# A change to a kernel

A Trainium2 kernel in raw Bass. Each change is traced through the code before it is run; then its result is given, and at the end why.

## The inputs

From the reference program:

~~~python
kernel_name = 'mk_decoder_preln_d2_seqx_r4_066f32'
~~~

The reference program's inputs, by name, type and shape:

~~~text
x: float32 [2, 512, 256]
ctx_1024: float32 [2, 1024, 256]
mask_Bx1x1xS2_if1: int32 [2, 1, 1, 1024]
L0_attn_norm_w: float32 [256]
L0_attn_r_w1: float32 [32, 256]
L0_attn_r_b1: float32 [32]
L0_attn_r_w2: float32 [3, 32]
L0_attn_r_b2: float32 [3]
L0_attn_in_proj_w: float32 [1160, 256]
L0_attn_conv_w: float32 [640, 4]
L0_attn_conv_b: float32 [640]
L0_attn_dt_bias: float32 [8]
L0_attn_A_log: float32 [8]
L0_attn_D_param: float32 [8]
L0_attn_gnorm_w: float32 [512]
L0_attn_out_proj_w: float32 [256, 512]
L0_xattn_wq: float32 [256, 256]
L0_xattn_bq: float32 [256]
L0_xattn_wk: float32 [256, 256]
L0_xattn_bk: float32 [256]
L0_xattn_wv: float32 [256, 256]
L0_xattn_bv: float32 [256]
L0_xattn_wo: float32 [256, 256]
L0_xattn_bo: float32 [256]
L0_ffn_w_router: float32 [256, 8]
L0_ffn_b_router: float32 [8]
L0_ffn_w1: float32 [8, 256, 512]
L0_ffn_b1: float32 [8, 512]
L0_ffn_w2: float32 [8, 512, 256]
L0_ffn_b2: float32 [8, 256]
L1_attn_proj_q: float32 [8, 256, 128]
L1_attn_proj_k: float32 [256, 128]
L1_attn_proj_v: float32 [256, 128]
L1_attn_proj_o: float32 [8, 256, 128]
L1_xattn_Wq: float32 [256, 256]
L1_xattn_Wkv: float32 [32, 256]
L1_xattn_Wc: float32 [256, 256]
L1_ffn_Wr: float32 [8, 256]
L1_ffn_W1: float32 [8, 256, 1024]
L1_ffn_b1: float32 [8, 1024]
L1_ffn_Wo: float32 [1024, 256]
L1_ffn_bo: float32 [256]
L1_ffn_gamma: float32 [256]
L1_ffn_beta: float32 [256]
~~~

## The kernel

This version passes the check below. Parts that the changes do not touch are left out, as marked.

~~~python
from contextlib import ExitStack
import concourse.bass as bass
from concourse import mybir
ALU = mybir.AluOpType
ACT = mybir.ActivationFunctionType
AX = mybir.AxisListType
F32 = mybir.dt.float32
BF16 = mybir.dt.bfloat16
I32 = mybir.dt.int32
U32 = mybir.dt.uint32
U16 = mybir.dt.uint16
P = 128
B, S, D = 2, 512, 256
T = B * S
NT = T // P
TB = S // P
AREA = 16384
# ... lines 18 to 23 stand in the diff
    def link(self, ins):
        self.n += 1
        ins.then_inc(self.sem, 1)
        self.eng.wait_ge(self.sem, self.n)
# ... lines 28 to 37 left out
def normalise_vector(dve, src, dst, mv, rstd, rstd_ready, normed, first=0):
# ... lines 39 to 47 left out
        tiles = slice(b * TB, (b + 1) * TB)
# ... lines 49 to 53 left out
class NextStatistics:
    LN_EPS = 1e-05
    def __init__(self, sh, sem):
        self.sh = sh
        self.st6_ready, self.var_ready, self.eps_added, self.rstd_ready = (
            sem("next_" + n) for n in ("st6_ready", "var_ready", "eps_added", "rstd_ready"))
# ... lines 60 to 67 left out
    def gpsimd(self, pool, batches=range(B)):
# ... lines 69 to 78 stand in the diff
                last = pe.transpose(PS[:, KD * b + k, i * P:(i + 1) * P],
                                    XN[:, b * TB + i, k * P:(k + 1) * P], ident[:, :])
            last.then_inc(done, 1)
def spare_matmuls(pe, sh, bank, n):
    for i in range(n):
        pe.matmul(sh.PS[:, bank, :], sh.identb[:, :], sh.identb[:, :].unsqueeze(1).to_broadcast([P, TB, P]), start=True,
                  stop=True, skip_group_check=True)
class Shared:
    pass
class Area:
    def __init__(self, whole):
        self.whole, self.used = whole, 0
    def take(self, shape, dt=F32):
        words = 1
        for n in shape[1:]:
            words *= n
        words = words * mybir.dt.size(dt) // 4
        flat = self.whole[0:shape[0], self.used:self.used + words]
        self.used += words
        if dt != F32:
            flat = flat.bitcast(dt)
        names = "abcd"[:len(shape) - 1]
        return flat.rearrange(f"p ({' '.join(names)}) -> p {' '.join(names)}", **dict(zip(names, shape[1:])))
class ExpertWeights:
    EXP = 8
    def __init__(self, nc, ctx, sh, A, layer):
        self.first = layer == 0
        self.pre = "e_" if self.first else "g_"
        self.F = 512 if self.first else 1024
        self.KF = self.F // P
        area = Area(sh.area)
        self.W1 = area.take([P, KD, self.EXP * self.F])
        self.W2 = area.take([P, self.KF, self.EXP * D]) if self.first else None
        self.A = A
        self.loaded = ctx.enter_context(nc.semaphore(self.pre + "weights_loaded"))
        self.loads = (2 if self.first else 1) * self.EXP
# ... lines 115 to 123 left out
class StageSemaphores:
    def __init__(self, nc):
        self.nc, self.held = nc, []
    def enter_context(self, semaphore):
        handle = semaphore.__enter__()
        self.held.append((semaphore, handle))
        return handle
    def clear(self):
        nums = sorted(h.num for _, h in self.held)
        starts = [n for n in nums if n - 1 not in nums]
        ends = [n + 1 for n in nums if n + 1 not in nums]
        for lo, hi in zip(starts, ends):
            self.nc.all_engine_barrier(sems_to_clear=range(lo, hi))
        self.release()
    def release(self):
        for semaphore, _ in self.held:
            semaphore.__exit__(None, None, None)
def mamba_stage(nc, ctx, sh, A):
    HEADS, HD, DI, DS, TAPS = 8, 64, 512, 64, 4
# ... lines 143 to 149 left out
    PS, X, XN, XT, ident, identb = sh.PS, sh.X, sh.XN, sh.XT, sh.ident, sh.identb
    stage = ExitStack()
    mhalf = sh.mhalf
    def sb(name, shape, dt=F32):
        return stage.enter_context(nc.sbuf_tensor("m_" + name, shape, dt))
    def sem(name):
        return ctx.enter_context(nc.semaphore("m_" + name))
    area, early = Area(sh.area), Area(sh.early)
    XC = [early.take([P, B, PAD + S]) for n in range(2)]
    CV = [early.take([P, B, S]) for n in range(2)]
    w_in = early.take([P, KD, 2 * DI + 2 * DS + HEADS])
# ... lines 161 to 168 left out
    tri, ones = sb("tri", [P, P]), sb("ones", [P, P])
# ... lines 170 to 178 left out
    lg, mxl, pr, psm = sb("lg", [P, B, 3]), sb("mxl", [P, B]), sb("pr", [P, B, 3]), sb("psm", [P, B])
    pmam = sb("pmam", [P, B])
    dtf, dtb = sb("dtf", [HEADS, T]), sb("dtb", [HEADS, 1])
    ab, sp, dt, dA, La, R1, wend, expLa, dec, dw = (
        sb(n, [P, NT, HEADS]) for n in ("ab", "sp", "dt", "dA", "La", "R1", "wend", "expLa", "dec", "dw"))
# ... lines 184 to 195 left out
    small_in, w_in_in, w_out_in, sel_in = (sem(n) for n in ("small_in", "w_in_in", "w_out_in", "sel_in"))
    set_done, var_ready, eps_added, rstd_ready, normed = (
        sem(n) for n in ("set_done", "var_ready", "eps_added", "rstd_ready", "normed"))
    xT_done, xT_ready, masks_made = sem("xT_done"), sem("xT_ready"), sem("masks_made")
    hid_mm, hid_ready, hidB_ready, lg_mm, lg_ready, pr_exp, pr_ready = (
        sem(n) for n in ("hid_mm", "hid_ready", "hidB_ready", "lg_mm", "lg_ready", "pr_exp", "pr_ready"))
    dt_mm, dt_taken, dtT_mm, sp_ready, negA_ready, dA_ready = (
        sem(n) for n in ("dt_mm", "dt_taken", "dtT_mm", "sp_ready", "negA_ready", "dA_ready"))
    nwc_in, dev_ready = sem("nwc_in"), sem("dev_ready")
    la_mm, wend_ready, ltok_ready, lp_mm, lp_ready, dl_ready, dec_ready, dw_ready, dr_ready = (
        sem(n) for n in ("la_mm", "wend_ready", "ltok_ready", "lp_mm", "lp_ready", "dl_ready", "dec_ready",
                         "dw_ready", "dr_ready"))
    proj_done, proj_taken, conv_ready, silu_ready = (
        sem(n) for n in ("proj_done", "proj_taken", "conv_ready", "silu_ready"))
    bg_mm, bg_ready = sem("bg_mm"), sem("bg_ready")
    xh_mm, xd_ready, xt_copied, xds_ready, xhd_ready = (
        sem(n) for n in ("xh_mm", "xd_ready", "xt_copied", "xds_ready", "xhd_ready"))
    d_mm, e_ready, w_ready, y_mm, y_ready, yg_ready = (
        sem(n) for n in ("d_mm", "e_ready", "w_ready", "y_mm", "y_ready", "yg_ready"))
    i_mm, t1_ready, t1_sum, st_mm, sd_ready, st_ready = (
        sem(n) for n in ("i_mm", "t1_ready", "t1_sum", "st_mm", "sd_ready", "st_ready"))
    sq_ready, ms_ready, rms_ready, rr_ready = (sem(n) for n in ("sq_ready", "ms_ready", "rms_ready", "rr_ready"))
    ygT_mm, ygT_ready, out_mm, out_taken = (sem(n) for n in ("ygT_mm", "ygT_ready", "out_mm", "out_taken"))
# ... lines 219 to 504 left out
            def take(n):
                what, _, m = convs[n]
                w = cwbc[:, TAPS - 1:TAPS] if what == "bc" else cwx[:, m, TAPS - 1:TAPS]
                for b in range(B):
                    j = 2 * n + b
                    act.wait_ge(proj_done, j + 1)
                    src = PS[:, 4 + j % 4, :]
                    if b == 0 and n >= 2:
                        act.wait_ge(conv_ready, n - 1)
                    if j == 0:
                        act.wait_ge(set_done, 1)
                    act.activation(XC[n % 2][:, b, PAD:PAD + S], src, ACT.Copy)
                    if n >= 2:
                        act.wait_ge(silu_ready, n - 1)
                    act.activation(CV[n % 2][:, b, :], src, ACT.Identity, scale=w).then_inc(proj_taken, 1)
# ... lines 520 to 767 left out
HEADS, HD = 16, 16
GH = 4
NG = HEADS // GH
UNITS = B * NG
VW = HD + 1
MW = 32
# ... lines 774 to 779 left out
class Attention:
    def __init__(self, nc, ctx, stage, PS, name, NK, KH, ident, identb, loads, NQ=3, NKB=3):
        def sb(n, shape, dt=F32):
            return stage.enter_context(nc.sbuf_tensor(name + n, shape, dt))
        def sem(n):
            return ctx.enter_context(nc.semaphore(name + n))
        self.PS, self.ident, self.identb, self.loads = PS, ident, identb, loads
# ... lines 787 to 790 left out
        self.E = [sb(f"E{n}", [P, GH, S]) for n in range(2)]
        self.mx = sb("mx", [P, TB, GH, 2])
        self.m = sb("m", [P, TB, GH])
# ... lines 794 to 800 stand in the diff
            sem(n) for n in ("s_done", "max_done", "m_ready", "mT_done", "q_ready",
                             "st_done", "exp_done", "av_done", "o_copied", "oT_done", "o_normed", "rc_ready"))
# ... lines 803 to 814 left out
    def tensor(self, pe, between=None, meanwhile=None, prologue=None, during=None, before_maxima=None):
        PS, KT, C = self.PS, self.KT, self.C
# ... lines 817 to 867 left out
        def step(u):
            for kt in range(KT):
# ... lines 870 to 886 left out
                if u == UNITS - 1:
                    meanwhile(pe, kt, KT)
# ... lines 889 to 896 stand in the diff
        for u in range(UNITS):
            step(u)
        values(UNITS - 1, KT - 1)
# ... lines 900 to 904 left out
    def vector(self, dve, between=None, meanwhile=None, prologue=None, during=None):
        PS, C, KT = self.PS, self.C, self.KT
# ... lines 907 to 935 left out
        def normalise(u):
            src = PS[:, 7, :].rearrange("p (t j c) -> p t j c", t=TB, j=GH)
# ... lines 938 to 947 stand in the diff
# ... lines 948 to 971 left out
    def scalar(self, act, during=None):
        PS, KT = self.PS, self.KT
# ... lines 974 to 1001 left out
        for u in range(UNITS):
# ... lines 1003 to 1019 stand in the diff
            for qt in range(TB):
                last = pe.transpose(self.sh.PS[:, k, qt * P:(qt + 1) * P],
                                    self.sh.XN[:, b * TB + qt, k * P:(k + 1) * P], self.sh.ident[:, :])
            last.then_inc(self.oT_done, 1)
# ... lines 1024 to 1038 left out
                self.project(pe, range(n * TB // 2, (n + 1) * TB // 2))
# ... lines 1040 to 1054 stand in the diff
            dve.wait_ge(self.following.rstd_ready, 1)
            for i in range(TB):
                dve.tensor_scalar(sh.XN[:, i, :], sh.X[:, i, :], sh.mv[:, i, 0:1], sh.rstd[:, i:i + 1],
                                  ALU.subtract, ALU.mult).then_inc(self.first_normed, 1)
        for i in range(b * TB, (b + 1) * TB):
            dve.wait_ge(self.out_mm, i + 1)
            dve.tensor_tensor(sh.X[:, i, :], sh.X[:, i, :], sh.PS[:, self.bank(i), 0:D],
                              ALU.add).then_inc(self.out_taken, 1)
# ... lines 1063 to 1068 stand in the diff
        self.xn_ready, self.xT_done, self.xT_ready = (
            ctx.enter_context(nc.semaphore(name + n)) for n in ("xn_ready", "xT_done", "xT_ready"))
# ... lines 1071 to 1073 left out
    def stored(self, eng, b):
        if b >= self.first:
            eng.wait_ge(self.xn_ready, b + 1 - self.first)
    def tensor(self, pe):
# ... lines 1078 to 1086 stand in the diff
    RING = (6, 5, 3, 4, 7)
    FIRST = 2
    def __init__(self, nc, ctx, sh, A):
        def sem(n):
            return ctx.enter_context(nc.semaphore("keys_" + n))
        early = Area(sh.early)
        self.PS, self.A = sh.PS, A
        self.ctxT = early.take([P, KD, B * self.NK])
        self.wq, self.wk, self.wv = (early.take([P, KD, D]) for _ in range(3))
        early.used = 2 * (B * (3 + S) + B * S) + KD * 1160
        self.mask = early.take([P, B, self.NK])
        self.bq, self.bk = early.take([P, KD]), early.take([P, KD])
        self.ktc = early.take([TAIL_ROWS, 2])
        self.maski = self.mask.bitcast(I32)
        self.mask_in, self.wk_in, self.rest_in = sem("mask_in"), sem("wk_in"), sem("rest_in")
        self.ctx_in = [sem(f"ctx_in{b}") for b in range(B)]
        self.mm, self.masked = sem("mm"), sem("masked")
    def load(self, sp):
        A, NK = self.A, self.NK
# ... lines 1106 to 1128 left out
def cross_stage(nc, ctx, sh, A):
    NK = 1024
    PS, X, XN, XT, keys = sh.PS, sh.X, sh.XN, sh.XT, sh.keys
    stage = ExitStack()
    def sb(name, shape, dt=F32):
        return stage.enter_context(nc.sbuf_tensor("c_" + name, shape, dt))
    def sem(name):
        return ctx.enter_context(nc.semaphore("c_" + name))
    area = Area(sh.area)
    KT = NK // P
    wo, bo = sb("wo", [P, KD, D]), sb("bo", [P, D])
    VB = sb("VB", [P, UNITS, KT, GH, VW])
    loads = 1 + sum(map(len, KEY_SLOTS)) + 1 + sum(map(len, QUERY_SLOTS))
    at = Attention(nc, ctx, stage, PS, "c_a", NK, GH, sh.ident, sh.identb, loads)
    at.V = VB
# ... lines 1144 to 1146 left out
    KP = [area.take([P, B, KD, NK], BF16) for _ in range(3)]
    QP = [area.take([P, KD, T], BF16) for _ in range(3)]
    F, R = ([area.take([P, BANK]) for _ in range(4)] for _ in "FR")
    FK = [at.E[1][:, n, :] for n in range(2)]
# ... lines 1151 to 1156 stand in the diff
    p0_ready, p1_ready, p2_ready, r_ready = sem("p0_ready"), sem("p1_ready"), sem("p2_ready"), sem("r_ready")
    far_r_ready, far_p2_ready, xb_ready = sem("far_r_ready"), sem("far_p2_ready"), sem("xb_ready")
# ... lines 1159 to 1181 left out
    def value_rows(t):
        b, kt = divmod(t, KT)
        return VB[:, b * NG:(b + 1) * NG, kt, :, 0:HD]
    def spread_heads(src):
        return src.rearrange("p (g h c) -> p g h c", g=NG, h=GH)
# ... lines 1187 to 1193 stand in the diff
            def tails(u):
                sp.dma_start(at.Qs[u % 3][TAIL:ROWS, :, :].rearrange("r h n -> r (h n)").bitcast(U16),
                             A["q_tail"]).then_inc(at.loaded[u % 3], 16)
                sp.wait_ge(tails_set, u // NG + 1)
                sp.dma_start(at.Ks[u % 3][TAIL:ROWS, :, :], ktail[:, u // NG, :].unsqueeze(1)
                             .to_broadcast([TAIL_ROWS, GH, NK])).then_inc(at.loaded[u % 3], 16)
            def key_part(u, p):
                b, g = divmod(u, NG)
                src = KP[p][g % 2 * 64:g % 2 * 64 + 64, b, g // 2, :]
                for slot in KEY_SLOTS[p]:
                    sp.dma_start(at.Ks[u % 3][slot * HD:(slot + 1) * HD, :, :], src).then_inc(at.loaded[u % 3], 16)
            def query_part(u, p):
                b, g = divmod(u, NG)
                src = QP[p][g % 2 * 64:g % 2 * 64 + 64, g // 2, b * S:(b + 1) * S]
# ... lines 1208 to 1223 left out
            sp.dma_start(wo[:, :, :], A["c_wo"]).then_inc(wo_in, 16)
            sp.dma_start(bo[:, :], A["c_bo"]).then_inc(wo_in, 16)
            sp.dma_start(bvc[:, :, :], A["c_bv"]).then_inc(wo_in, 16)
# ... lines 1227 to 1232 stand in the diff
        @block.gpsimd
        def _(pool):
            pool.memset(VB[:, :, :, :, HD:VW], 1.0).then_inc(v_ones, 1)
# ... lines 1236 to 1290 left out
            def prologue(dve, c):
                for n in {0: (5,), 2: (6,), 3: (7,)}.get(c, ()):
                    take_far_keys(n)
# ... lines 1294 to 1296 left out
        def _(act):
# ... lines 1298 to 1368 left out
            act.activation(bvo[:, :], bank("bo", 0)[:, 0:D], ACT.Copy).then_inc(a_taken, 1)
            def late_values(act, u, kt):
                if kt == 4 and u < UNITS // B:
# ... lines 1372 to 1377 stand in the diff
                pe.wait_ge(xn_ready, b + 1)
                for k in range(KD):
                    j = KD * b + k
                    if j >= 3:
                        pe.wait_ge(xT_ready, j - 2)
# ... lines 1383 to 1404 left out
            def make_values(t, dst):
                for k in range(KD):
                    last = pe.matmul(dst, ctxT[:, k, t * P:(t + 1) * P], wv[:, k, :], start=(k == 0), stop=(k == KD - 1),
                                     skip_group_check=True)
# ... lines 1409 to 1412 left out
            pe.wait_ge(keys.rest_in, 80)
            make_queries(0)
            transposes(1)
            make_keys(4)
# ... lines 1417 to 1423 stand in the diff
                    make_keys(5 + c)
                if 4 <= c < 8:
                    for t in range(2 * (c - 4), 2 * (c - 3)):
                        make_values(t, ring("v", t)[:, 0:D])
                if c == 8:
                    dst = ring("bo", 0)
                    pe.wait_ge(wo_in, 48)
                    for k in range(KD):
                        last = pe.matmul(dst[:, 0:D], bvc[:, k, :], wo[:, k, :], start=(k == 0), stop=(k == KD - 1))
                    last.then_inc(bo_mm, 1)
# ... lines 1434 to 1465 left out
    PS, X, XN, XT = sh.PS, sh.X, sh.XN, sh.XT
    stage = ExitStack()
    def sb(name, shape, dt=F32):
        return stage.enter_context(nc.sbuf_tensor("s_" + name, shape, dt))
    def sem(name):
        return ctx.enter_context(nc.semaphore("s_" + name))
    queries = sh.queries = FirstQueries(nc, sh.held, sem, sh, A)
    nm = Norm(nc, ctx, sh, "s_n")
    nm.xn_loaded = sh.xn_back
    following = NextStatistics(sh, sem)
    wq, wo = sb("wq", [P, H, KD, DK]), sb("wo", [P, H, D])
# ... lines 1477 to 1485 left out
    wq_in, wo_in = sem("wq_in"), sem("wo_in")
# ... lines 1487 to 1489 left out
        sem(n) for n in ("s_mm", "mx_ready", "nmx_ready", "p_ready", "rs_ready", "pn_ready", "t_mm", "pt_ready"))
# ... lines 1491 to 1674 left out
    def __init__(self, nc, ctx, A):
        def sb(n, shape):
            return ctx.enter_context(nc.sbuf_tensor("ctx_" + n, shape, F32))
        NK = A["h_ctxT"].shape[2]
        self.NKT = NK // P
        self.ctxT = sb("T", [P, KD, NK])
        self.w = sb("w", [P, KD, 2 * HD])
        self.kv = sb("kv", [P, self.NKT, 2 * HD])
        self.rows = nc.dram_tensor("ctx_rows", [NK, 2 * HD], F32, kind="Internal").ap()
        self.loaded, self.mm, self.ready, self.stored = (
            ctx.enter_context(nc.semaphore("ctx_" + n)) for n in ("loaded", "mm", "ready", "stored"))
        self.A = A
# ... lines 1687 to 1703 left out
    def __init__(self, nc, ctx, sem, sh, A):
        self.w = ctx.enter_context(nc.sbuf_tensor("hq_w", [P, KD, D], F32))
        self.QF = ctx.enter_context(nc.sbuf_tensor("hq_QF", [P, KD, T], F32))
        self.sh, self.A = sh, A
        self.w_in, self.normed, self.xT_done, self.xT_ready, self.mm, self.ready = (
            sem("hq_" + n) for n in ("w_in", "normed", "xT_done", "xT_ready", "mm", "ready"))
# ... lines 1710 to 1712 left out
        sh = self.sh
# ... lines 1714 to 1719 left out
        PS = self.sh.PS
# ... lines 1721 to 1732 left out
    def scalar(self, act):
        for k in range(KD):
            act.wait_ge(self.xT_done, k + 1)
            act.activation(self.sh.XT[:, k, 0:S], self.sh.PS[:, k, :], ACT.Copy).then_inc(self.xT_ready, 1)
        for m in range(KD):
            act.wait_ge(self.mm, m + 1)
            act.activation(self.QF[:, m, 0:S], self.sh.PS[:, 2 + m, :], ACT.Copy).then_inc(self.ready, 1)
def hard_cross_stage(nc, ctx, sh, A):
    NK = 1024
    PS, X, XN, XT = sh.PS, sh.X, sh.XN, sh.XT
    stage = ExitStack()
    def sb(name, shape, dt=F32):
        return stage.enter_context(nc.sbuf_tensor("h_" + name, shape, dt))
    def sem(name):
        return ctx.enter_context(nc.semaphore("h_" + name))
    wq, QF = sh.queries.w, sh.queries.QF
    wc = sb("wc", [P, KD, D])
# ... lines 1750 to 1752 left out
    at = Attention(nc, ctx, stage, PS, "h_a", S, 1, sh.ident, sh.identb, loads, NQ, B)
    at.V, at.value_unit, at.key_buffer = V, lambda u: u // NG, lambda u: u // NG
# ... lines 1755 to 1763 left out
    wc_in = sem("wc_in")
    xn_ready, xT_done, xT_ready = sem("xn_ready"), sem("xT_done"), sem("xT_ready")
# ... lines 1766 to 1770 left out
        sem(n) for n in ("ends_set", "ks_own", "ks_ready", "kT_mm", "k_ready", "v_ready"))
# ... lines 1772 to 1778 stand in the diff
# ... lines 1779 to 1784 left out
    with stage, nc.Block() as block:
# ... lines 1786 to 1791 stand in the diff
            def query_part(u, p):
                b, g = divmod(u, NG)
                src = QP[p][g % 2 * 64:g % 2 * 64 + 64, g // 2, b * S:(b + 1) * S]
                for slot in QUERY_SLOTS[p]:
                    sp.dma_start(at.Qs[u % NQ][slot * HD:(slot + 1) * HD, :, :], src).then_inc(at.loaded[u % NQ], 16)
# ... lines 1797 to 1871 left out
            def prologue(dve, c):
                if c < TB - 1:
                    best(TB + 1 + c)
# ... lines 1875 to 1880 left out
        def _(act):
# ... lines 1882 to 1913 left out
            def during(act, u, kt):
                if (u, kt) == (0, 2):
# ... lines 1916 to 1921 stand in the diff
                pe.wait_ge(xn_ready, TB)
                for k in range(KD):
# ... lines 1924 to 1926 left out
                    last.then_inc(xT_done, 1)
# ... lines 1928 to 1957 left out
# ... lines 1958 to 1966 stand in the diff
                if (u, kt) == (0, 1):
                    pe.wait_ge(at.q_ready, GH // 2)
                    pe.wait_ge(at.q_upper_ready, GH // 2)
# ... lines 1970 to 1982 left out
    def __init__(self, nc, ctx, stage, PS, pre, bank):
        def sb(n, shape, dt=F32):
            return stage.enter_context(nc.sbuf_tensor(pre + n, shape, dt))
        def sem(n):
            return ctx.enter_context(nc.semaphore(pre + n))
        W = self.W
        self.bank = PS[:, bank, :]
        self.const = sb("const", [P, 3 * W + 2 * P + 2 * NT + 1])
        c = Area(self.const)
        self.tri, self.iota_m = c.take([P, P]), c.take([P, P])
        self.iota, self.iotaP, self.trash = c.take([P, W]), c.take([P, W]), c.take([P, W])
        self.reverse, self.next_tile, self.rowid = c.take([P, NT]), c.take([P, NT]), c.take([P, 1])
        self.ge, self.TH = sb("ge", [P, NT, W]), sb("TH", [P, NT, W])
        self.tile1, self.r = sb("tile1", [P, NT]), sb("r", [P, NT])
        self.R = sb("R", [P, NT, P], BF16)
        self.V = sb("V", [P, NT, 2, W], BF16)
        self.d, self.src = sb("d", [P, W]), sb("src", [P, W], U32)
        self.V_ready, self.R_ready, self.mm, self.src_ready = (sem(n) for n in ("V_ready", "R_ready", "mm", "src_ready"))
# ... lines 2001 to 2006 left out
        c.link(dve.scalar_tensor_tensor(out=self.r[:, :], in0=self.tile1[:, :], scalar=-float(P), in1=slotf[:, :],
                                        op0=ALU.mult, op1=ALU.add))
# ... lines 2009 to 2029 left out
        c.link(dve.scalar_tensor_tensor(out=self.d[:, :], in0=self.bank[:, W:2 * W], scalar=float(P), in1=self.d[:, :],
                                        op0=ALU.mult, op1=ALU.add))
        dve.tensor_scalar(self.src[:, :], self.d[:, :], -float(P), 0.0, ALU.add, ALU.max).then_inc(self.src_ready, 1)
def experts0_stage(nc, ctx, sh, A):
    sh.context = Context(nc, sh.held, A)
    sh.wk, sh.wv = (sh.held.enter_context(nc.sbuf_tensor("s_" + n, [P, KD, P], F32)) for n in ("wk", "wv"))
    weights = sh.weights[0]
    EXP, F, KF = weights.EXP, weights.F, weights.KF
    TILES = SLOT_TILES
    RING = 3
    PS, X, XN, XT = sh.PS, sh.X, sh.XN, sh.XT
    stage = ExitStack()
    def sb(name, shape, dt=F32):
        return stage.enter_context(nc.sbuf_tensor("e_" + name, shape, dt))
    def sem(name):
        return ctx.enter_context(nc.semaphore("e_" + name))
# ... lines 2046 to 2054 stand in the diff
    lg, ex = sb("lg", [P, NT, EXP]), sb("ex", [P, NT, EXP])
    top, first_of = sb("top", [P, NT]), sb("first_of", [P, NT])
    hit = sb("hit", [P, NT, EXP])
    OHb = sb("OHb", [P, NT, EXP], BF16)
# ... lines 2059 to 2062 left out
    count = sb("count", [P, EXP])
    cmp_ = sb("cmp", [P, EXP, EXP])
    tiles, upto, base = sb("tiles", [P, EXP]), sb("upto", [P, EXP]), sb("base", [P, EXP])
# ... lines 2066 to 2075 left out
    Zs = [sb(f"Z{n}", [P, 2 * D]) for n in range(RING)]
# ... lines 2077 to 2084 stand in the diff
        sem(n) for n in ("rows_stored", "dest_ready", "vp_ready", "prob_mm", "prob_ready"))
    xsT_mm, xsT_ready, w1_mm, h_sum, hT_mm, hT_ready, w2_mm = (
        sem(n) for n in ("xsT_mm", "xsT_ready", "w1_mm", "h_sum", "hT_mm", "hT_ready", "w2_mm"))
    xb_ready, z_ready, st_ready, var_ready, eps_added, rstd_ready, out_ready = (
        sem(n) for n in ("xb_ready", "z_ready", "st_ready", "var_ready", "eps_added", "rstd_ready", "out_ready"))
# ... lines 2090 to 2096 left out
        return slice(half * D, (half + 1) * D)
# ... lines 2098 to 2104 stand in the diff
            for b in range(B):
                i = slice(b * TB, (b + 1) * TB)
                nm.stored(sp, b)
                sp.dma_start(whole[:, i, rows_of(0)], XN[:, i, :]).then_inc(rows_stored, 16)
            sp.dma_start(B1[:, :], A["e_b1"].to_broadcast([P, EXP * F])).then_inc(b_in, 16)
            sp.dma_start(B2[:, :], A["e_b2"]).then_inc(b_in, 16)
# ... lines 2111 to 2157 left out
        def _(dve):
# ... lines 2159 to 2169 stand in the diff
            turn = inv.reverse.unsqueeze(1).to_broadcast(wide)
            c.link(dve.tensor_tensor(hit[:, :, :], lg[:, :, :], best, ALU.is_ge))
            c.link(dve.tensor_tensor(hit[:, :, :], hit[:, :, :], turn, ALU.mult))
            c.link(dve.tensor_reduce(first_of[:, :], hit[:, :, :], AX.X, ALU.max))
            dve.tensor_tensor(OHb[:, :, :], turn, first_of[:, :].unsqueeze(2).to_broadcast(wide),
# ... lines 2175 to 2181 stand in the diff
            dve.wait_ge(ones_set, 2)
            c.link(dve.tensor_tensor_scan(upto[:, :], one8[:, :], tiles[:, :], 0.0, ALU.mult, ALU.add))
            c.link(dve.tensor_tensor(base[:, :], upto[:, :], tiles[:, :], ALU.subtract))
# ... lines 2185 to 2273 left out
                    take_x(t + 2)
# ... lines 2275 to 2287 stand in the diff
            hot = OHb[:, :, :].rearrange("p i e -> p (i e)")
            pe.matmul(PS[:, 5, 0:NT * EXP], trib[:, :], hot, start=True, stop=False, skip_group_check=True)
            for i in range(1, NT):
# ... lines 2291 to 2297 stand in the diff
                pe.wait_ge(vp_ready, 3)
# ... lines 2299 to 2350 left out
def experts1_stage(nc, ctx, sh, A):
    sh.held.close()
    weights = sh.weights[1]
    EXP, F, KF = weights.EXP, weights.F, weights.KF
# ... lines 2355 to 2358 left out
    PS, X, XN, XT = sh.PS, sh.X, sh.XN, sh.XT
    SR = sh.XX[:, :].rearrange("p (t c) -> p t c", t=NT)
    stage = ExitStack()
    def sb(name, shape, dt=F32):
        return stage.enter_context(nc.sbuf_tensor("g_" + name, shape, dt))
    def sem(name):
# ... lines 2365 to 2371 stand in the diff
    trib, ones = sb("trib", [P, P], BF16), sb("ones", [P, P], BF16)
# ... lines 2373 to 2375 left out
    lg = sb("lg", [P, NT, EXP])
    top, first_of = sb("top", [P, NT]), sb("first_of", [P, NT])
    hit = sb("hit", [P, NT, EXP])
    OHb = sb("OHb", [P, NT, EXP], BF16)
    count, upto, base = sb("count", [P, EXP]), sb("upto", [P, EXP]), sb("base", [P, EXP])
# ... lines 2381 to 2396 left out
    Yo = [sb(f"Yo{n}", [P, D]) for n in range(2)]
# ... lines 2398 to 2405 stand in the diff
        sem(n) for n in ("xn_stored", "rows_stored", "pair_src_ready", "ids_ready"))
# ... lines 2407 to 2409 left out
        sem(n) for n in ("xsT_mm", "xsT_ready", "w1_mm", "h_sum", "h_ready", "h_added"))
# ... lines 2411 to 2416 left out
        return 7 if t < NT - 1 else 0
# ... lines 2418 to 2424 stand in the diff
                i = slice(b * TB, (b + 1) * TB)
                nm.stored(sp, b)
                sp.dma_start(xn_rows.rearrange("(t p) c -> p t c", p=P)[:, i, :], XN[:, i, :]).then_inc(xn_stored, 16)
            sp.dma_start(B1[:, :], A["g_b1"].to_broadcast([P, EXP * F])).then_inc(b1_in, 16)
            whole = rows.rearrange("(t p) c -> p t c", p=P)
# ... lines 2430 to 2436 left out
        def _(pool):
# ... lines 2438 to 2441 left out
            def gather(p):
                if p >= RING:
                    pool.wait_ge(xsT_mm, p - RING + 1)
                src = inv.src if p == 0 else pair_src
# ... lines 2446 to 2454 left out
            def add_rest(t):
                pool.wait_ge(rest_gathered[t % 4], 16 * (t // 4 + 1))
                pool.tensor_tensor(SR[:, t, 0:D], SR[:, t, 0:D], B2[:, :], ALU.add).then_inc(rest_ready, 1)
                pool.tensor_tensor(SR[:, t, D:2 * D], SR[:, t, D:2 * D], gb[:, 1, :], ALU.add).then_inc(rest_ready, 1)
            for p in range(RING):
                gather(p)
            pool.wait_ge(nm.xT_done, KD * B)
            for p in range(RING, PAIRS):
                gather(p)
                t = p - RING - 3
                if t == 0:
# ... lines 2466 to 2491 left out
        def _(dve):
# ... lines 2493 to 2495 left out
            dve.wait_ge(const_in, 16)
# ... lines 2497 to 2503 stand in the diff
            c.link(dve.tensor_tensor(hit[:, :, :], hit[:, :, :], turns, ALU.mult))
            c.link(dve.tensor_reduce(first_of[:, :], hit[:, :, :], AX.X, ALU.max))
            dve.tensor_tensor(OHb[:, :, :], turns, first_of[:, :].unsqueeze(2).to_broadcast(wide),
# ... lines 2507 to 2513 stand in the diff
# ... lines 2514 to 2637 left out
# ... lines 2638 to 2650 stand in the diff
            hot = OHb[:, :, :].rearrange("p i e -> p (i e)")
            pe.matmul(PS[:, 5, 0:NT * EXP], trib[:, :], hot, start=True, stop=False, skip_group_check=True)
            for i in range(1, NT):
# ... lines 2654 to 2660 stand in the diff
# ... lines 2661 to 2724 left out
    A = {}
# ... lines 2726 to 2757 left out
        A[n] = dim_major(A[n])
# ... lines 2759 to 2766 left out
    A["e_small"] = np.concatenate([ktile(I["L0_ffn_w_router"]).reshape(P, -1), rows(I["L0_ffn_b_router"])], axis=1)
# ... lines 2768 to 2775 left out
    A["g_wr"] = ktile(I["L1_ffn_Wr"].T)
# ... lines 2777 to 2792 left out
    sh.const_in = ctx.enter_context(nc.semaphore("const_in"))
    sh.x_in = [ctx.enter_context(nc.semaphore(f"x_in{b}")) for b in range(B)]
# ... lines 2795 to 2805 left out
def decoder(nc, A, out, stages=None):
    ctx = ExitStack()
    with ctx:
        sh = Shared()
        sh.PS = ctx.enter_context(nc.psum_tensor("PS", [P, 8, BANK], F32))
        sh.XX = ctx.enter_context(nc.sbuf_tensor("X", [P, 2 * NT * D], F32))
        sh.X, sh.XN = (sh.XX[:, h * NT * D:(h + 1) * NT * D].rearrange("p (t c) -> p t c", t=NT) for h in range(2))
        sh.XT = ctx.enter_context(nc.sbuf_tensor("XT", [P, KD, T], F32))
# ... lines 2814 to 2816 left out
        sh.ident = ctx.enter_context(nc.sbuf_tensor("ident", [P, P], F32))
        sh.identb = ctx.enter_context(nc.sbuf_tensor("identb", [P, P], BF16))
        sh.area = ctx.enter_context(nc.sbuf_tensor("area", [P, AREA], F32))
# ... lines 2820 to 2822 left out
# ... lines 2823 to 2840 stand in the diff
# ... lines 2841 to 2851 left out
~~~

## The check

Each version is built for the chip and then run in the instruction-level simulator with its race detector on. The run must end, and the outputs must be finite and agree with the reference within bounds. A version can fail by a data race, a semaphore race, a deadlock, NaN or inf, wrong values, a read of memory that it has not written, or a refusal by the build. The simulator fills memory that was never written with NaN and refuses most reads of bytes that still belong to an earlier tile.

## Change 1, to the kernel above

~~~diff
--- before.py
+++ after.py
@@ -18,6 +18,7 @@
 EARLY = 8488
 KD = D // P
 BANK = 512
+ROUTER_BANK, EXPERTS = 6, 8
 class Chain:
     def __init__(self, eng, sem):
         self.eng, self.sem, self.n = eng, sem, 0
@@ -69,10 +70,10 @@
         inverse_deviations_gpsimd(pool, self.sh.mhalf, self.sh.mv, self.sh.rstd, self.LN_EPS,
                                   self.var_ready, self.eps_added, self.rstd_ready, batches)
 def transposes_tensor(pe, PS, XN, ident, ready, per_batch, done, loaded=None, first=0):
-    for b in range(B):
+    for b in range(first, B):
         if loaded is not None:
             pe.wait_ge(loaded[b], 16)
-        elif b >= first:
+        else:
             pe.wait_ge(ready, (b + 1 - first) * per_batch)
         for k in range(KD):
             for i in range(TB):
@@ -794,7 +795,6 @@
         self.MT = sb("MT", [P, TB, GH, MW], BF16)
         self.Oraw = sb("Oraw", [P, S])
         self.rc = sb("rc", [P, TB, GH])
-        self.Otok = sb("Otok", [P, UNITS, TB, GH * HD])
         self.loaded = [sem(f"loaded{n}") for n in range(NQ)]
         (self.s_done, self.max_done, self.m_ready, self.mT_done, self.q_ready,
          self.st_done, self.exp_done, self.av_done, self.o_copied, self.oT_done, self.o_normed, self.rc_ready) = (
@@ -889,8 +889,8 @@
         for c in range(C + 1):
             for j in range(GH):
                 scores(c // C, c % C, j)
-            if prologue:
-                prologue(pe, c)
+                if prologue:
+                    prologue(pe, c, j)
         if between:
             between()
         maxima_transposes(0)
@@ -938,10 +938,11 @@
             dve.wait_ge(self.oT_done, u + 1)
             dve.reciprocal(self.rc[:, :, :], src[:, :, :, HD]).then_inc(self.rc_ready, 1)
             dve.wait_ge(self.rc_ready, u + 1)
+            b, g = divmod(u, NG)
+            self.wait_rows_read(dve, b)
             dve.tensor_tensor(
-                self.Otok[:, u, :, :].rearrange("p t (j c) -> p (t j) c", j=GH),
-                PS[:, 7, :].rearrange("p (t c) -> p t c", c=MW)[:, :, 0:HD],
-                self.rc[:, :, :].rearrange("p t j -> p (t j)").unsqueeze(2).to_broadcast([P, TB * GH, HD]),
+                self.XN[:, b * TB:(b + 1) * TB, g * GH * HD:(g + 1) * GH * HD].rearrange("p t (j c) -> p t j c", j=GH),
+                src[:, :, :, 0:HD], self.rc[:, :, :].unsqueeze(3).to_broadcast([P, TB, GH, HD]),
                 ALU.mult).then_inc(self.o_normed, 1)
         def step(u):
             for kt in range(KT):
@@ -1003,17 +1004,19 @@
             step(u)
         copy_output(UNITS - 1)
 class OutputProjection:
-    def __init__(self, at, sh, sem, w, w_in, w_loads, biased=None):
+    def __init__(self, at, sh, sem, w, w_in, w_loads, router, router_in, biased=None):
         self.biased = biased
+        self.router, self.router_in = router, router_in
         self.following = NextStatistics(sh, sem)
         self.at, self.sh, self.w, self.w_in, self.w_loads = at, sh, w, w_in, w_loads
-        self.o_placed, self.oT_done, self.oT_ready, self.out_mm, self.out_taken, self.first_normed = (
-            sem("po_" + n) for n in ("o_placed", "oT_done", "oT_ready", "out_mm", "out_taken", "first_normed"))
+        self.oT_done, self.oT_ready, self.out_mm, self.out_taken, self.first_normed = (
+            sem("po_" + n) for n in ("oT_done", "oT_ready", "out_mm", "out_taken", "first_normed"))
+        self.first_xT_done, self.first_xT_ready = sem("po_first_xT_done"), sem("po_first_xT_ready")
     @staticmethod
     def bank(i):
         return i % 2 if i < TB else 2 + i % 4
     def transposes(self, pe, b):
-        pe.wait_ge(self.o_placed, b + 1)
+        pe.wait_ge(self.at.o_normed, (b + 1) * NG)
         if b > 0:
             pe.wait_ge(self.out_taken, TB * b)
         for k in range(KD):
@@ -1040,15 +1043,30 @@
     def tensor(self, pe):
         self.transposes(pe, 1)
         self.project(pe, range(TB, NT))
-        spare_matmuls(pe, self.sh, 7, 12)
+        self.first_logits(pe)
+        spare_matmuls(pe, self.sh, 7, 4)
+    def first_logits(self, pe):
+        PS, XN, XT = self.sh.PS, self.sh.XN, self.sh.XT
+        pe.wait_ge(self.first_normed, TB)
+        for k in range(KD):
+            for i in range(TB):
+                last = pe.transpose(PS[:, k, i * P:(i + 1) * P], XN[:, i, k * P:(k + 1) * P], self.sh.ident[:, :])
+            last.then_inc(self.first_xT_done, 1)
+        pe.wait_ge(self.router_in, 16)
+        pe.wait_ge(self.first_xT_ready, KD)
+        router_products(pe, PS, XT, self.router, range(TB))
+    def scalar(self, act):
+        sh = self.sh
+        act.wait_ge(self.oT_done, KD * B)
+        act.activation(sh.XT[:, KD - 1, S:T], sh.PS[:, KD - 1, :], ACT.Copy).then_inc(self.oT_ready, 1)
+        for k in range(KD):
+            act.wait_ge(self.first_xT_done, k + 1)
+            act.activation(sh.XT[:, k, 0:S], sh.PS[:, k, :], ACT.Copy).then_inc(self.first_xT_ready, 1)
     def vector(self, dve, b):
         sh = self.sh
-        dve.wait_ge(self.at.o_normed, (b + 1) * NG)
         if self.biased is not None:
             dve.wait_ge(self.biased, 1)
-        dve.tensor_copy(sh.XN[:, b * TB:(b + 1) * TB, :].rearrange("p t (g c) -> p g t c", g=NG),
-                        self.at.Otok[:, b * NG:(b + 1) * NG, :, :]).then_inc(self.o_placed, 1)
-        for k in range(KD):
+        for k in range(KD - b):
             dve.wait_ge(self.oT_done, b * KD + k + 1)
             dve.tensor_copy(sh.XT[:, k, b * S:(b + 1) * S], sh.PS[:, k, :]).then_inc(self.oT_ready, 1)
         if b == 1:
@@ -1063,6 +1081,12 @@
             self.following.tile(dve, i, self.out_taken, i + 1)
         if b == 1:
             dve.wait_ge(self.first_normed, TB)
+def router_products(pe, PS, XT, w, tiles):
+    for i in tiles:
+        for k in range(KD):
+            last = pe.matmul(PS[:, ROUTER_BANK, i * EXPERTS:(i + 1) * EXPERTS], XT[:, k, i * P:(i + 1) * P], w[:, k, :],
+                             start=(k == 0), stop=(k == KD - 1), skip_group_check=True)
+    return last
 class Norm:
     def __init__(self, nc, ctx, sh, name, first=0):
         self.sh, self.xn_loaded, self.first = sh, None, first
@@ -1078,9 +1102,9 @@
         transposes_tensor(pe, self.sh.PS, self.sh.XN, self.sh.ident, self.xn_ready, 1, self.xT_done, self.xn_loaded,
                           self.first)
     def scalar(self, act):
-        for g in range(KD * B):
+        for g in range(KD * self.first, KD * B):
             b, k = divmod(g, KD)
-            act.wait_ge(self.xT_done, g + 1)
+            act.wait_ge(self.xT_done, g + 1 - KD * self.first)
             act.activation(self.sh.XT[:, k, b * S:(b + 1) * S], self.sh.PS[:, g, :], ACT.Copy).then_inc(self.xT_ready, 1)
 class EarlyKeys:
     NK = 1024
@@ -1151,6 +1175,7 @@
     RK = [at.E[1][:, 2 + n, :] for n in range(2)]
     RQ = at.E[0][:, 0, :]
     xn_ready, xT_done, xT_ready = sem("xn_ready"), sem("xT_done"), sem("xT_ready")
+    router_in = sem("router_in")
     wo_in, tails_set, v_ones = sem("wo_in"), sem("tails_set"), sem("v_ones")
     q_mm, v_mm, bo_mm = sem("q_mm"), sem("v_mm"), sem("bo_mm")
     k_taken, q0_taken, a_taken = sem("k_taken"), sem("q0_taken"), sem("a_taken")
@@ -1187,7 +1212,8 @@
     def late_bank(t):
         return PS[:, 7, t % 2 * D:(t % 2 + 1) * D]
     VLATE = KT // (UNITS // B)
-    projection = OutputProjection(at, sh, sem, wo, wo_in, 3, xb_ready)
+    projection = OutputProjection(at, sh, sem, wo, wo_in, 3, sh.router[0], router_in, xb_ready)
+    at.XN, at.wait_rows_read = XN, lambda dve, b: dve.wait_ge(xT_done, KD * (b + 1))
     with stage, nc.Block() as block:
         @block.sync
         def _(sp):
@@ -1227,6 +1253,7 @@
             at.sync(sp, load, lambda: None)
             for n in range(3):
                 sp.wait_ge(at.loaded[n], 16 * loads * len(range(n, UNITS, 3)))
+            sp.dma_start(sh.router_small[:, :], A["e_small"]).then_inc(router_in, 16)
             sp.wait_ge(xb_ready, 1)
             for e in range(ExpertWeights.EXP):
                 sh.weights[0].load_expert(sp, e)
@@ -1372,6 +1399,7 @@
                     for t in range(KT + VLATE * u, KT + VLATE * (u + 1)):
                         take_values(t)
             at.scalar(act, during=late_values)
+            projection.scalar(act)
         @block.tensor
         def _(pe):
             def transposes(b):
@@ -1417,7 +1445,9 @@
             make_keys(5)
             make_queries(1)
             pe.wait_ge(xT_ready, KD * B)
-            def prologue(pe, c):
+            def prologue(pe, c, j):
+                if j < GH - 1:
+                    return
                 if c in (0, 3):
                     make_queries(2 + c // 3)
                 if c in (1, 2):
@@ -1772,7 +1802,9 @@
     found = [sem(f"found{b}") for b in range(B)]
     NQC = B * KD
     at.wait_values = lambda pe, b: pe.wait_ge(v_ready, b + 1)
-    projection = OutputProjection(at, sh, sem, wc, wc_in, 1)
+    router_in = sem("router_in")
+    projection = OutputProjection(at, sh, sem, wc, wc_in, 1, sh.router[1], router_in)
+    at.XN, at.wait_rows_read = XN, lambda dve, b: dve.wait_ge(xT_done, KD * b)
     def chunk(n):
         b, m = divmod(n, KD)
         return slice(None), m, slice(b * S, (b + 1) * S)
@@ -1786,6 +1818,7 @@
         @block.sync
         def _(sp):
             sp.dma_start(wc[:, :, :], A["h_wc"]).then_inc(wc_in, 16)
+            sp.dma_start(sh.router[1], A["g_wr"]).then_inc(router_in, 16)
             def tails(u):
                 sp.dma_start(at.Qs[u % NQ][TAIL:ROWS, :, :].rearrange("r h n -> r (h n)").bitcast(U16),
                              A["q_tail"]).then_inc(at.loaded[u % NQ], 16)
@@ -1916,6 +1949,7 @@
                     take_keys(1)
             act.wait_ge(far_p2_ready, NQC - 1)
             at.scalar(act, during=during)
+            projection.scalar(act)
         @block.tensor
         def _(pe):
             def transposes():
@@ -1958,9 +1992,11 @@
             context_scores(TB)
             found_keys(0)
             context_scores(TB + 1)
-            def prologue(pe, c):
-                if c < TB - 2:
+            def prologue(pe, c, j):
+                if c < TB - 2 and j == GH - 1:
                     context_scores(TB + 2 + c)
+                if c == TB - 1 and j == 2:
+                    spare_matmuls(pe, sh, 3, 10)
             def between():
                 pe.wait_ge(idx_ready, NT)
             def during(pe, u, kt):
@@ -2046,9 +2082,7 @@
     nm = Norm(nc, ctx, sh, "e_n", 1)
     inv = SlotInverse(nc, ctx, stage, PS, "e_inv_", 3)
     W1, W2 = weights.W1, weights.W2
-    small = sb("small", [P, KD * EXP + EXP])
-    area = Area(small)
-    wr, br = area.take([P, KD, EXP]), area.take([P, EXP])
+    wr, br = sh.router[0], sh.router_bias
     B1, B2 = sb("B1", [P, EXP * F]), sb("B2", [P, EXP * D])
     trib, ones = sb("trib", [P, P], BF16), sb("ones", [P, P], BF16)
     one8 = sb("one8", [P, EXP])
@@ -2077,8 +2111,7 @@
     st6, mv, rstd = sb("st6", [P, TILES, 6]), sb("mv", [P, TILES, 2]), sb("rstd", [P, TILES])
     rows_in = nc.dram_tensor("e_rows_in", [T, 2 * D], F32, kind="Internal").ap()
     rows_out = nc.dram_tensor("e_rows_out", [T + SLOTS, 2 * D], F32, kind="Internal").ap()
-    const_in, small_in, b_in, ones_set, trib_made = (
-        sem(n) for n in ("const_in", "small_in", "b_in", "ones_set", "trib_made"))
+    const_in, b_in, ones_set, trib_made = (sem(n) for n in ("const_in", "b_in", "ones_set", "trib_made"))
     own, lg_mm, oh_ready, lg_ready, ex_ready, rank_mm, ext_ready = (
         sem(n) for n in ("own", "lg_mm", "oh_ready", "lg_ready", "ex_ready", "rank_mm", "ext_ready"))
     rows_stored, dest_ready, vp_ready, prob_mm, prob_ready = (
@@ -2098,7 +2131,6 @@
     with stage, nc.Block() as block:
         @block.sync
         def _(sp):
-            sp.dma_start(small[:, :], A["e_small"]).then_inc(small_in, 16)
             sp.dma_start(inv.const[:, :], A["inv_const"]).then_inc(const_in, 16)
             whole = rows_in.rearrange("(t p) c -> p t c", p=P)
             sp.dma_start(whole[:, :, rows_of(1)], X[:, :, :]).then_inc(rows_stored, 16)
@@ -2159,11 +2191,10 @@
             nm.vector(dve)
             c = Chain(dve, own)
             wide = [P, NT, EXP]
-            dve.wait_ge(small_in, 16)
             dve.wait_ge(const_in, 16)
             dve.tensor_copy(trib[:, :], inv.tri).then_inc(trib_made, 1)
             dve.wait_ge(lg_mm, 1)
-            c.link(dve.tensor_tensor(lg[:, :, :], PS[:, 4, 0:NT * EXP].rearrange("p (i e) -> p i e", i=NT),
+            c.link(dve.tensor_tensor(lg[:, :, :], PS[:, ROUTER_BANK, 0:NT * EXP].rearrange("p (i e) -> p i e", i=NT),
                                      br.unsqueeze(1).to_broadcast(wide), ALU.add))
             c.link(dve.tensor_reduce(top[:, :], lg[:, :, :], AX.X, ALU.max))
             best = top[:, :].unsqueeze(2).to_broadcast(wide)
@@ -2175,7 +2206,7 @@
                               ALU.is_equal).then_inc(oh_ready, 1)
             dve.tensor_tensor(lg[:, :, :], lg[:, :, :], best, ALU.subtract).then_inc(lg_ready, 1)
             dve.wait_ge(rank_mm, 1)
-            c.link(dve.tensor_copy(count[:, :], PS[:, 6, 0:EXP]))
+            c.link(dve.tensor_copy(count[:, :], PS[:, 4, 0:EXP]))
             c.link(dve.tensor_tensor(cmp_[:, :, :], count[:, :].unsqueeze(2).to_broadcast([P, EXP, EXP]),
                                      inv.iotaP[:, 0:EXP].unsqueeze(1).to_broadcast([P, EXP, EXP]), ALU.is_gt))
             c.link(dve.tensor_reduce(tiles[:, :], cmp_[:, :, :], AX.X, ALU.add))
@@ -2275,13 +2306,8 @@
         @block.tensor
         def _(pe):
             nm.tensor(pe)
-            pe.wait_ge(small_in, 16)
-            for i in range(NT):
-                pe.wait_ge(nm.xT_ready, KD * (i // TB + 1))
-                for k in range(KD):
-                    last = pe.matmul(PS[:, 4, i * EXP:(i + 1) * EXP], XT[:, k, i * P:(i + 1) * P], wr[:, k, :],
-                                     start=(k == 0), stop=(k == KD - 1), skip_group_check=True)
-            last.then_inc(lg_mm, 1)
+            pe.wait_ge(nm.xT_ready, KD)
+            router_products(pe, PS, XT, wr, range(TB, NT)).then_inc(lg_mm, 1)
             pe.wait_ge(oh_ready, 1)
             pe.wait_ge(ones_set, 2)
             pe.wait_ge(trib_made, 1)
@@ -2291,7 +2317,7 @@
                 pe.matmul(PS[:, 5, i * EXP:NT * EXP], ones[:, :], hot[:, 0:(NT - i) * EXP], start=False,
                           stop=(i == NT - 1), skip_group_check=True)
             for i in range(NT):
-                last = pe.matmul(PS[:, 6, 0:EXP], ones[:, :], OHb[:, i, :], start=(i == 0), stop=(i == NT - 1))
+                last = pe.matmul(PS[:, 4, 0:EXP], ones[:, :], OHb[:, i, :], start=(i == 0), stop=(i == NT - 1))
             last.then_inc(rank_mm, 1)
             inv.tensor(pe)
             def spread_probabilities():
@@ -2365,7 +2391,7 @@
         return ctx.enter_context(nc.semaphore("g_" + name))
     nm = Norm(nc, ctx, sh, "g_n", 1)
     inv = SlotInverse(nc, ctx, stage, PS, "g_inv_", 7)
-    wr = sb("wr", [P, KD, EXP])
+    wr = sh.router[1]
     W1 = weights.W1
     W2 = sb("W2", [P, KF, D])
     B1, B2 = sb("B1", [P, EXP * F]), sb("B2", [P, D])
@@ -2398,8 +2424,8 @@
     xn_rows = nc.dram_tensor("g_xn_rows", [T, D], F32, kind="Internal").ap()
     rows = nc.dram_tensor("g_rows", [T, 2 * D], F32, kind="Internal").ap()
     out_rows = sh.out.rearrange("p i d -> (p i) d")
-    wr_in, iota_in, b1_in, w2_in, rest_in, ones_set, hall_zero = (
-        sem(n) for n in ("wr_in", "iota_in", "b1_in", "w2_in", "rest_in", "ones_set", "hall_zero"))
+    iota_in, b1_in, w2_in, rest_in, ones_set, hall_zero = (
+        sem(n) for n in ("iota_in", "b1_in", "w2_in", "rest_in", "ones_set", "hall_zero"))
     own, lg_mm, oh_ready, rank_mm, ext_ready, trib_made, const_in = (
         sem(n) for n in ("own", "lg_mm", "oh_ready", "rank_mm", "ext_ready", "trib_made", "const_in"))
     xn_stored, rows_stored, pair_src_ready, ids_ready = (
@@ -2418,7 +2444,6 @@
     with stage, nc.Block() as block:
         @block.sync
         def _(sp):
-            sp.dma_start(wr[:, :, :], A["g_wr"]).then_inc(wr_in, 16)
             sp.dma_start(inv.const[:, :], A["inv_const"]).then_inc(const_in, 16)
             sp.dma_start(iota[:, :], A["iota"]).then_inc(iota_in, 16)
             for b in range(B):
@@ -2497,7 +2522,7 @@
             dve.wait_ge(iota_in, 16)
             dve.tensor_copy(trib[:, :], inv.tri).then_inc(trib_made, 1)
             dve.wait_ge(lg_mm, 1)
-            c.link(dve.tensor_copy(lg[:, :, :], PS[:, 4, 0:NT * EXP].rearrange("p (i e) -> p i e", i=NT)))
+            c.link(dve.tensor_copy(lg[:, :, :], PS[:, ROUTER_BANK, 0:NT * EXP].rearrange("p (i e) -> p i e", i=NT)))
             c.link(dve.tensor_reduce(top[:, :], lg[:, :, :], AX.X, ALU.max))
             turns = inv.reverse.unsqueeze(1).to_broadcast(wide)
             c.link(dve.tensor_tensor(hit[:, :, :], lg[:, :, :], top[:, :].unsqueeze(2).to_broadcast(wide), ALU.is_ge))
@@ -2507,7 +2532,7 @@
                               ALU.is_equal).then_inc(oh_ready, 1)
             NE = NT * EXP
             dve.wait_ge(rank_mm, 1)
-            c.link(dve.tensor_copy(count[:, :], PS[:, 6, 0:EXP]))
+            c.link(dve.tensor_copy(count[:, :], PS[:, 4, 0:EXP]))
             dve.wait_ge(ones_set, 2)
             c.link(dve.tensor_tensor_scan(upto[:, :], one8[:, :], count[:, :], 0.0, ALU.mult, ALU.add))
             c.link(dve.tensor_tensor(base[:, :], upto[:, :], count[:, :], ALU.subtract))
@@ -2638,13 +2663,8 @@
         @block.tensor
         def _(pe):
             nm.tensor(pe)
-            pe.wait_ge(wr_in, 16)
-            for i in range(NT):
-                pe.wait_ge(nm.xT_ready, KD * (i // TB + 1))
-                for k in range(KD):
-                    last = pe.matmul(PS[:, 4, i * EXP:(i + 1) * EXP], XT[:, k, i * P:(i + 1) * P], wr[:, k, :],
-                                     start=(k == 0), stop=(k == KD - 1), skip_group_check=True)
-            last.then_inc(lg_mm, 1)
+            pe.wait_ge(nm.xT_ready, KD)
+            router_products(pe, PS, XT, wr, range(TB, NT)).then_inc(lg_mm, 1)
             pe.wait_ge(oh_ready, 1)
             pe.wait_ge(ones_set, 2)
             pe.wait_ge(trib_made, 1)
@@ -2654,7 +2674,7 @@
                 pe.matmul(PS[:, 5, i * EXP:NT * EXP], ones[:, :], hot[:, 0:(NT - i) * EXP], start=False,
                           stop=(i == NT - 1), skip_group_check=True)
             for i in range(NT):
-                last = pe.matmul(PS[:, 6, 0:EXP], ones[:, :], OHb[:, i, :], start=(i == 0), stop=(i == NT - 1))
+                last = pe.matmul(PS[:, 4, 0:EXP], ones[:, :], OHb[:, i, :], start=(i == 0), stop=(i == NT - 1))
             last.then_inc(rank_mm, 1)
             inv.tensor(pe)
             spare_matmuls(pe, sh, 0, 9)
@@ -2823,18 +2843,24 @@
         sh.xn_back = [ctx.enter_context(nc.semaphore(f"xn_back{b}")) for b in range(B)]
         sh.x_back = ctx.enter_context(nc.semaphore("x_back"))
         sh.out = out
+        router = Area(ctx.enter_context(nc.sbuf_tensor("router", [P, (2 * KD + 1) * EXPERTS], F32)))
+        sh.router_small = router.whole[:, 0:(KD + 1) * EXPERTS]
+        sh.router = [router.take([P, KD, EXPERTS])]
+        sh.router_bias = router.take([P, EXPERTS])
+        sh.router.append(router.take([P, KD, EXPERTS]))
         sh.held = ctx.enter_context(ExitStack())
         constants(nc, ctx, sh, A)
         sh.early_held = ctx.enter_context(ExitStack())
         sh.early = sh.early_held.enter_context(nc.sbuf_tensor("early", [P, EARLY], F32))
         sh.keys = EarlyKeys(nc, ctx, sh, A)
         stages = STAGES if stages is None else stages
-        for n, s in enumerate(stages):
-            s(nc, own := StageSemaphores(nc), sh, A)
-            if n + 1 < len(stages):
+        own = StageSemaphores(nc)
+        for s in stages:
+            s(nc, own, sh, A)
+            if s in (cross_stage, hard_cross_stage):
                 own.clear()
-            else:
-                own.release()
+                own = StageSemaphores(nc)
+        own.release()
 def kernel(**inputs):
     import numpy as _np
     import concourse.bacc as _bacc
~~~

### Trace

1. Hunks in order.
- Constants: `ROUTER_BANK, EXPERTS = 6, 8`.
- `transposes_tensor`: the loop becomes `range(first, B)`, and every trip waits.
- `Attention`: `Otok` goes. The prologue is called per `(c, j)`. `normalise` writes `self.XN` after `wait_rows_read`.
- `OutputProjection`: `o_placed` goes; `first_xT_done` and `first_xT_ready` arrive. PE waits `at.o_normed`. A `scalar` method copies bank 1 and then the first-half XT. `first_logits` writes banks 0, 1 and 6. The spare matmuls drop from 12 to 4.
- `router_products`: new, writes bank 6.
- `Norm.scalar`: starts at `KD * first`, with waits shifted down.
- Cross stage: `router_in`, a load of `router_small`, `at.XN`, `projection.scalar`, prologue signature.
- Hard cross stage: the same, but with a load of `sh.router[1]` instead, plus ten spare matmuls into bank 3.
- Experts0 and experts1: own router loads removed, logits read from bank 6, counts moved to bank 4, logits made only for tiles 4 to 7.
- `decoder`: a `router` tensor; semaphores held over several stages and cleared after the two cross stages.

2. Constants: D = 256 and P = 128 give KD = 2. B = 2, S = 512, TB = 4, NT = 8. `EXP = 8` matches `EXPERTS`.

3. Space and new names. `router` takes (2*2+1)*8 = 40 words, 160 bytes per partition. `Otok` gave back 8*4*64*4 = 8192 bytes. The area is cut as 16 words for `router[0]`, 8 for the bias and 16 for `router[1]`. `router_small` covers words 0 to 23, the same layout as the old `small`. Space is no issue.

4. `normalise` operands. Output `[P, 4, 4, 16]` in SBUF has steps 256, 16, 1. `src` comes from bank 7 with c = 512/16 = 32, cut to 16. `rc` is broadcast with step 0 on the last axis. All three shapes are `[P, TB, GH, HD]`, three free dimensions each, which matches the three 3-D patterns the Trainium skill gives for this instruction. Only one tensor input is in PSUM, which is allowed.

5. Can `normalise` overwrite XN rows that the PE has yet to read? In the cross stage, batch b waits `xT_done` at 2 or 4, that is, until the query transposes of that batch are done. In the hard cross stage the printed transposes sit under `pe.wait_ge(xn_ready, TB)` with KD increments. Batch 0 waits 0, its queries having been made earlier by `FirstQueries`; batch 1 waits 2. The counts agree with the producers.

6. Output transposes. Units 0 to 3 write batch 0, and PE waits `o_normed` at 4; batch 1 waits 8. The increment hangs on the writing instruction, so removing the `o_placed` copy leaves the read ordered.

7. The split copy. For b = 1, DVE copies `range(KD - 1)`, i.e. k = 0, and ACT copies k = 1 after `oT_done >= 4`. Total `oT_ready` is still 2 + 1 + 1 = 4. Whether `project` waits on the full total before reading stands in lines left out.

8. `first_logits`. `first_normed` reaches 4 once DVE has normalised tiles 0 to 3. Those XN rows were read by the batch 0 transposes, whose `oT_done` DVE waited on. Banks 0 and 1 were read by the copies that feed `project`. ACT fills `XT[:, k, 0:S]` and PE waits `first_xT_ready >= 2` and `router_in >= 16`. The logits for tiles 0 to 3 land in bank 6, columns 0 to 31.

9. Does bank 6 survive until the expert stage? Norm with first = 1 writes banks 2 and 3. The matmuls for tiles 4 to 7 write columns 32 to 63. Each `start=True` clears the bits over the bank but not the data, and every group closes before the next begins. Counts moved from bank 6 to bank 4 and ranks stay in bank 5. The printed accesses leave the first 32 columns alone.

10. Norm counts with first = 1. `transposes_tensor` now runs only b = 1: it waits `(1 + 1 - 1) * 1 = 1`, then for k = 0 and k = 1 executes `last.then_inc(done, 1)`. So `xT_done` ends at 2; before the change it ended at 4. `Norm.scalar` runs g = 2, 3 and waits `g + 1 - 2` = 1, 2, which fits. `xT_ready` ends at 2, and PE in both expert stages waits `KD` = 2, which fits too.

11. Every other waiter on these two semaphores needs the new total. Experts1 builds `nm = Norm(nc, ctx, sh, "g_n", 1)`, so first = 1. Its gpsimd block, untouched by the diff, has:
`for p in range(RING): gather(p)`, then `pool.wait_ge(nm.xT_done, KD * B)`.
That asks for 2 * 2 = 4. The printed producer of `nm.xT_done` is `transposes_tensor` through `Norm.tensor`, called once by `nm.tensor(pe)`, and it now supplies 2. `first_logits` increments `po_first_xT_done`, a different semaphore, so the missing two increments are not made up there.

12. Could a value carried over raise it? `g_nxT_done` is made inside experts1 through its own `ctx`, a fresh `StageSemaphores` after the clear that follows the hard cross stage. No printed earlier stage increments it.

13. What follows: Pool stops before `for p in range(RING, PAIRS): gather(p)`. The later gathers and `add_rest` never issue, so consumers of later pairs never get their rows, and the run cannot end. No schedule avoids this, since the count depends on loop trips only.

14. Remaining places. In experts0 the removed `small_in` waits are stood in for by PE's `router_in` wait in the cross stage; the order onto DVE rests on the end of the block, which is not printed. Semaphores held over mamba and cross number well over a hundred; the exact sum against the 256 on the core, of which some are reserved, cannot be formed. The spare matmuls into bank 3 before the last scores of the hard prologue depend on bank use in lines left out.

15. Weighing. Steps 7 and 14 leave only possibilities resting on unseen lines. Step 11 is certain from printed lines: a wait for 4 on a semaphore that now stops at 2. Forecast: the kernel hangs in the last expert stage, with Pool waiting for ever on `nm.xT_done`.

Verdict before the run: it deadlocks (chance of passing: 4 in 100).

### Result

The version deadlocked.

~~~text
DeadlockException: Deadlock detected!
simulate(): machine quiescent with 5 timeline(s) still parked — deadlock:
  Core 0: PL is stuck at I-11042 (EventSemaphore, just before kernel.py:2473): g_nxT_done (Sem244) is 2 and must be >= 4. Everything found on this core that adds to it has run; PE I-12080 (Matmult, kernel.py:80) is the last in program order.
  Core 0: PE is stuck at I-12225 (EventSemaphore, just before kernel.py:2688): g_gathered0 (Sem141) is 16 and must be >= 32. PL I-11045 (DMACopy, kernel.py:2473) would add 16, but comes 2 instructions after I-11042, where PL is stuck; 3 more instructions would add to it.
  Core 0: ACT is stuck at I-11987 (EventSemaphore, just before kernel.py:2642): g_xsT_mm (Sem144) is 3 and must be >= 4. PE I-12227 (Matmult, kernel.py:2688) would add 1, but comes 2 instructions after I-12225, where PE is stuck; 11 more instructions would add to it.
  Core 0: DVE is stuck at I-11376 (EventSemaphore, just before kernel.py:2587): g_w1_mm (Sem146) is 2 and must be >= 3. PE I-12266 (Matmult, kernel.py:2697) would add 1, but comes 14 instructions after I-12225, where PE is stuck; 12 more instructions would add to it.
  Core 0: SP is stuck at I-12951 (EventSemaphore, just after kernel.py:2460): barrier_Pool_Activation_PE_DVE_SP_release (Sem97) is 0 and must be >= 1. PL I-12954 (EventSemaphore) would add 4, but comes 102 instructions after I-11042, where PL is stuck.
~~~

## Trying a fix

Step 11 found this fault. The message has PL stuck with `g_nxT_done` at 2 against `>= 4`, the other four behind it. The repair must make Pool's wait ask for `KD`, the new total; extra increments would signal transposes this stage no longer makes.

~~~diff
--- before.py
+++ after.py
@@ -2484,5 +2484,5 @@
             for p in range(RING):
                 gather(p)
-            pool.wait_ge(nm.xT_done, KD * B)
+            pool.wait_ge(nm.xT_done, KD)
             for p in range(RING, PAIRS):
                 gather(p)
~~~

The count of 2 is reached by the two batch 1 transpose groups, so Pool goes on to the later gathers. Batch 0 of `XN` was transposed in the previous stage, before the barrier in `own.clear()`, so the lower count still covers every transpose that reads `XN`. The remaining risk is a race or another stale total in left-out lines after this point, which the hang hid; the message names no other root, so a pass is likely. Chance of passing: 88 in 100.

The patched version passed the check.

The run confirms that a count of 2 lets every engine finish and that the outputs agree with the reference; the patched version was not run on a chip. The patch cures the fault. It adds no order and gives up no part of the change: Pool still waits for both transpose groups that this stage makes. The printed code shows no other wait on `nm.xT_done` that asks for 4.

## Why change 1 failed

The rule comes from the code's counts and the message: a wait must ask for no more than its producers add. Before the change both halves were transposed in this stage, so the wait for `KD * B` was met.

A chip would hang too: the wait can never be met, and the Trainium skill's page "Debugging Trainium Hangs" lists unsatisfiable semaphore waits as a cause. Not run on a chip.

The trace in hindsight. Steps 10 and 11 decided it, and they hold. Step 12 rightly ruled out a carried-over value, and step 13's chain through Pool's later gathers matches the stuck PE wait.

Step 14 is wrong that the order of the router load onto DVE rests on an unprinted block end: `own.clear()` after `cross_stage` runs the printed `all_engine_barrier`, which PE reaches only after its wait on `router_in`. Left-out lines carried step 7 (`project`'s wait), and step 14's semaphore total and bank 3 use. The patched version passes with all of these unchanged, so the simulator raises no objection to them; what they do on a chip stays not run. No second fault was named as certain.

To carry over. When a change shortens a loop that increments a semaphore, recount the new total against every wait on that semaphore on every engine, including waits in blocks that the diff does not touch.
